# A change to a kernel

A Trainium2 kernel in raw Bass. Each change is traced through the code before it is run; then its result is given, and at the end why.

## The inputs

From the reference program:

~~~python
kernel_name = 'mk_audio_tower_d1_tok_audfeat256_r4_b17c08'
~~~

The reference program's inputs, by name, type and shape:

~~~text
x: float32 [32, 750, 64]
L0_tok_A_log: float32 [3, 64, 64]
L0_tok_D: float32 [3, 64]
L0_tok_W_dbc: float32 [3, 129, 64]
L0_tok_W_dt: float32 [3, 64, 1]
L0_tok_b_dt: float32 [3, 64]
L0_attn_Wqkv: float32 [192, 64]
L0_attn_bqkv: float32 [192]
L0_attn_Wproj: float32 [64, 64]
L0_attn_bproj: float32 [64]
L0_attn_temperature: float32 [1, 8, 1, 1]
L0_ffn_gate_w: float32 [64, 16]
L0_ffn_gate_b: float32 [16]
L0_ffn_w1: float32 [16, 64, 128]
L0_ffn_w2: float32 [16, 64, 128]
L0_ffn_w3: float32 [16, 128, 64]
~~~

## The kernel

This version passes the check below. Parts that the changes do not touch are left out, as marked.

~~~python
from contextlib import ExitStack
import concourse.bass as bass
from concourse import mybir
ALU = mybir.AluOpType
ACT = mybir.ActivationFunctionType
AXX = mybir.AxisListType.X
F32 = mybir.dt.float32
F32R = mybir.dt.float32r
BF16 = mybir.dt.bfloat16
I32 = mybir.dt.int32
BATCH, SEQ, C = 32, 750, 64
GROUPS, NB = 2, 8
NS = 64
LAYERS = 3
LEN = [750, 375, 187]
CW = [375, 375, 374]
NC = [16, 8, 4]
PEEL = 4
EXP_ZERO = -104.0
LN_EPS = 1e-5
H, D = 8, 8
NT = 187
TP = 94
TOK = 2 * TP
TILES = 2 * NB
QUARTERS = NB // 2
QC = 2 * TOK
QU = 8
QKVW = 216
SETUP_V = 2
NE, TOPK, HID = 16, 2, 128
QUAD = 288
FEATS = QUAD + 72
FT, FTN = 120, 3
NORM_EPS = 1e-12
BIG_NEG = -3.0e38
def program(nc, a, out):
    SCALE = float(D) ** 0.25
    with ExitStack() as ctx:
        def sb(name, shape, dt=F32):
            return ctx.enter_context(nc.sbuf_tensor(name, shape, dt))
        def sem(name):
            return ctx.enter_context(nc.semaphore(name))
        pairs = [ctx.enter_context(nc.psum_tensor(f"pair{i}", [128, 2, 512], F32)) for i in range(4)]
        bank = [pairs[i // 2][:, i % 2, :] for i in range(8)]
        x0 = sb("x0", [128, NB * 750])
        big = sb("big", [128, 24000])
        Bn, Cn = big[:, 0:6000], big[:, 6000:12000]
        delta, u = big[:, 12000:18000], big[:, 18000:24000]
        xl = [x0[:, :], big[:, 3000:6000], big[:, 9000:9000 + NB * 187]]
        tmp = sb("tmp", [128, 3256])
# ... lines 52 to 54 left out
        blocks = sb("blocks", [128, 128])
# ... lines 56 to 67 left out
        A = sb("A", [128, LAYERS, NS])
        AT = sb("AT", [64, LAYERS, 128])
# ... lines 70 to 95 left out
        fastblk = sb("fastblk", [128, 128])
        onehot = sb("onehot", [128, NS])
        count = sb("count", [1, 1], I32)
        Aslot = sb("Aslot", [128, NS])
        def two(at, n):
            return [tmp[:, at + n * j:at + n * j + n] for j in range(2)]
        eT, rT, uT, lT = (two(750 * k, 375) for k in range(4))
        bcT, gT = two(0, 750), two(1500, 750)
        dA, hT = two(0, 750), two(1500, 750)
        sel = tmp[:, 3000:3128]
        def pick(at, rows, n, count=2):
            return [big[0:rows, at + n * j:at + n * j + n] for j in range(count)]
        qF, kF = (([t.rearrange("p (u f) -> p u f", f=FEATS) for t in pick(at, TP, QU * FEATS)])
# ... lines 109 to 125 left out
        S = LAYERS
# ... lines 127 to 131 left out
        zeroed = sem("zeroed")
        setup_v = sem("setup_v")
        setup_a = sem("setup_a")
        x_in = sem("x_in")
        projz = [sem(f"projz{i}") for i in range(S)]
        proj = [sem(f"proj{i}") for i in range(S)]
        evac = [sem(f"evac{i}") for i in range(S)]
# ... lines 139 to 147 left out
        dec_v = [sem(f"dec_v{i}") for i in range(S)]
        dec_p = [sem(f"dec_p{i}") for i in range(S)]
        bcd = [sem(f"bcd{i}") for i in range(S)]
        gsum = [sem(f"gsum{i}") for i in range(S)]
        ug = [sem(f"ug{i}") for i in range(S)]
        y0 = [sem(f"y0{i}") for i in range(S)]
        seld = [sem(f"seld{i}") for i in range(S)]
        bcast = [sem(f"bcast{i}") for i in range(S)]
        decay = [sem(f"decay{i}") for i in range(S)]
        scan = [sem(f"scan{i}") for i in range(S)]
        hc = [sem(f"hc{i}") for i in range(S)]
        ysum = [sem(f"ysum{i}") for i in range(S)]
        pooled = sem("pooled")
# ... lines 161 to 184 left out
        out_v = sem("out_v")
# ... lines 186 to 204 left out
        PARAMS, LATER = 16 * len(first), 16 * len(later)
        KU = [n // 2 for n in NC]
        STEP = [3, 3, 5]
        DECV, DECP = 10, 3
        Q, LN = QUARTERS, 2 * QUARTERS
        NRV, NRA, GTN = 5, 3, 23
        FF = NE * 2
        FCH = QUARTERS
        def col(t, c, w):
            return t[:, bass.ds(c * w, w)]
        def wait_alone(eng, sem, value):
            eng.wait_ge(sem, value)
            eng.sem_inc(waited, 1)
        def over_slots(eng, skip, work):
            n = eng.value_load(count[0:1, 0:1], min_val=0, max_val=NS)
            with eng.Fori(0, PEEL) as s:
                with eng.If(n > s):
                    work(s)
                with eng.Else():
                    skip(s, 1)
            with eng.If(n > PEEL):
                with eng.Fori(PEEL, NS) as s:
                    work(s)
            with eng.Else():
                skip(PEEL, NS - PEEL)
            eng.nop()
        block = ctx.enter_context(nc.Block())
        @block.sync
        def _(sp):
            sp.sem_inc(out_d, 16)
            sp.dma_start(x0[:, :], a["x"][:, 0, :]).then_inc(x_in, 16)
            sp.wait_ge(zeroed, 2)
            for dst, src in later:
                sp.dma_start(dst, src).then_inc(later_in, 16)
            with sp.Fori(0, GROUPS) as g:
                with sp.If(g < 1):
                    sp.wait_ge(pooled, g * 3 + 1)
                    for i, name in enumerate(("w1", "w2")):
                        for k in range(2):
                            sp.dma_start(x0[64 * k:64 * k + 64, 2048 * i:2048 * i + 2048], a[name]).then_inc(staged, 16)
                    sp.wait_ge(split_v, 2)
                with sp.Else():
                    sp.nop()
                with sp.If(g < GROUPS - 1):
                    sp.wait_ge(pooled, g * 3 + 1)
                    sp.dma_start(x0[:, :], a["x"][:, 1, :]).then_inc(x_in, 16)
                with sp.Else():
                    sp.nop()
                with sp.Fori(0, FCH) as j:
                    sp.wait_ge(out_v, g * FCH + j + 2)
                    sp.dma_start(out[:, bass.ds((g * FCH + j) * 2, 2), :],
                                 resid[:, bass.ds(j * 2 * TOK, 2 * TOK)].rearrange("p (b t) -> p b t", b=2)[:, :, 0:NT]
                                 ).then_inc(out_d, 16)
            sp.wait_ge(out_d, 16 * (FCH * GROUPS + 1))
        @block.tensor
        def _(pe):
            for i in range(S):
                pe.sem_inc(gsum[i], 2)
                pe.sem_inc(bcast[i], KU[i])
            pe.sem_inc(at_p, 2)
            pe.sem_inc(down_p, 4)
            def scan_layer(g, l):
                n, w, U, x = NC[l], CW[l], KU[l], xl[l]
                if l:
                    wait_alone(pe, pooled, g * 3 + l)
                else:
                    wait_alone(pe, x_in, g * 16 + 16)
                with pe.Fori(0, n // 2) as i:
                    for k in range(2):
                        c = i * 2 + k
                        pe.wait_ge(relud[l], g * n + c + 1)
                        pe.matmul(bank[4 + k][:, 0:w], wZ[:, l, :], col(x, c, w), start=True, stop=True)\
                            .then_inc(projz[l], 1)
                        pe.wait_ge(evac[l], g * n + c + 1)
                        pe.matmul(bank[k][:, 0:w], wB[:, l, :], col(x, c, w), start=True, stop=True)
                        pe.matmul(bank[2 + k][:, 0:w], wC[:, l, :], col(x, c, w), start=True, stop=True)\
                            .then_inc(proj[l], 1)
                pe.wait_ge(dec_v[l], g * DECV + 2)
                pe.transpose(bank[6][:, 0:128], amax2[:, :, :].rearrange("p a n -> p (a n)"), ident[:, :])\
                    .then_inc(dec_p[l], 1)
                pe.wait_ge(dec_v[l], g * DECV + 5)
                pe.matmul(bank[6][:, 128:129], tri[:, :], slow[:, :], start=True, stop=True)
                pe.matmul(bank[6][0:1, 130:131], slow[0:64, :], ones64[:, :], start=True, stop=True)\
                    .then_inc(dec_p[l], 1)
                pe.wait_ge(dec_v[l], g * DECV + 9)
                pe.matmul(bank[6][:, 256:256 + NS], AT[:, l, :], onehot[0:64, :], start=True, stop=True)\
                    .then_inc(dec_p[l], 1)
                wait_alone(pe, dec_v[l], g * DECV + 10)
                with pe.Fori(0, U // 2) as i:
                    for k in range(2):
                        q = i * 2 + k
                        pe.wait_ge(bcd[l], g * U + q + 1)
                        pe.wait_ge(ug[l], g * U + q + 1)
                        for b in range(2):
                            mm = pe.matmul(pairs[2 + k][:, b, 0:w], fastblk[:, :], bcT[k][:, w * b:w * b + w],
                                           start=True, stop=True)
                        mm.then_inc(gsum[l], 1)
                wait_alone(pe, ug[l], g * U + U + 2)
                def work(s):
                    wait_alone(pe, seld[l], (g * NS + s) + 2)
                    with pe.Fori(0, U // 2) as i:
                        for k in range(2):
                            q = i * 2 + k
                            pe.wait_ge(hc[l], (g * NS + s) * U + q + 1)
                            for b in range(2):
                                pe.matmul(pairs[k][:, b, 0:w], sel, col(Bn, q * 2 + b, w), start=True, stop=True)
                            for b in range(2):
                                mm = pe.matmul(pairs[2 + k][:, b, 0:w], sel, col(Cn, q * 2 + b, w), start=True, stop=True)
                            mm.then_inc(bcast[l], 1)
                def skip(s, m):
                    pe.wait_ge(bcast[l], (g * NS + s) * U + U)
                    pe.sem_inc(bcast[l], m * U)
                over_slots(pe, skip, work)
            def attention(g):
                def center(r, m, dst):
                    pe.matmul(dst[:, 0:QC], centering[:, :], resid[:, QC * r:QC * r + QC], start=True, stop=True)\
                        .then_inc(cen_p, 1)
                def variance(r, m, dst):
                    pe.wait_ge(csq_a, g * LN + m + 1)
                    pe.matmul(dst[:, 0:QC], averaging[:, :], sqT[r % 2], start=True, stop=True).then_inc(var_p, 1)
                def project_qkv(r):
                    for i in range(4 * r, 4 * r + 4):
                        pe.wait_ge(qkv_v, g * TILES + i + 1)
                        pe.matmul(bank[i % 4][0:TP, 0:384], xn[r][:, TP * (i % 4):TP * (i % 4) + TP], wqkv[:, :],
                                  start=True, stop=True).then_inc(qkv_p, 1)
                def moments(n):
                    r = n // 2
# ... lines 332 to 359 left out
                def attend(n):
                    pe.wait_ge(kv_v, g * NB + n + 3)
                    pe.wait_ge(qt_a, g * FTN * NB + FTN * n + FTN + 2)
                    pe.wait_ge(att_v, g * NB + n + 1)
                    for k in range(2):
                        for f in range(FTN):
                            for b in range(2):
                                mm = pe.matmul(bank[4 + n % 2][64 * b:64 * b + 64, TOK * k:TOK * k + TOK],
                                               kvm[n % 2][:, k, FTN * b + f, :], qT[n % 2][:, f, TOK * b:TOK * b + TOK],
                                               start=(f == 0), stop=(f == FTN - 1))
                    mm.then_inc(at_p, 1)
                def project(r):
                    pe.wait_ge(att_v, g * NB + 2 * r + 4)
                    pe.wait_ge(lo_v, (g * Q + r) * 2) if r else None
                    pe.matmul(bank[6][:, 0:QC], wproj[:, :], attT[r % 2], start=True, stop=True).then_inc(pr_p, 1)
                def gates(r):
                    for t in range(4):
                        mm = pe.matmul(bank[6][0:TP, 2 * NE * t:2 * NE * t + 2 * NE], xn[Q + r][:, TP * t:TP * t + TP],
                                       gatew[:, :], start=True, stop=True)
                    mm.then_inc(gt_p, 1)
                def duplicate(r, b, dst):
                    for k in range(2):
                        mm = pe.matmul(dst[64 * k:64 * k + 64, 0:QC], ident[:, 64 * b:64 * b + 64], xn[Q + r],
                                       start=True, stop=True)
                    mm.then_inc(dup_p, 1)
                def dispatch_transposed(r):
                    pe.wait_ge(gt_v, (g * Q + r) * GTN + GTN)
                    for t in range(4):
                        mm = pe.transpose(dispatchT[:, TP * t:TP * t + TP],
                                          d3[:, r % 2, 2 * t:2 * t + 2, :].rearrange("p b e -> p (b e)"),
                                          identb[0:TP, 0:TP])
                    mm.then_inc(dt_p, 1)
                pe.wait_ge(later_in, LATER)
                pe.wait_ge(pooled, g * 3 + 3)
                for r in range(0, Q, 2):
                    for i in (r, r + 1):
                        pe.wait_ge(xn_v, g * LN + i - 1) if r else None
                        center(i, i, bank[4 + i % 2])
                    if r:
# ... lines 399 to 435 left out
            def experts(g):
                pe.wait_ge(split_v, 2)
                wait_alone(pe, dt_a, g * Q + Q)
                with pe.Fori(0, FCH) as j:
# ... lines 440 to 442 left out
                    def up(e, b, hi, lo, dst, signal):
                        cols = slice(HID * e, HID * e + HID)
                        pe.matmul(dst, hi[:, cols], xj[b], start=True, stop=False)
                        pe.matmul(dst, lo[:, cols], xj[b], start=False, stop=True).then_inc(signal, 1)
                    def down(e):
                        for b in range(2):
                            i = 2 * e + b
                            pe.wait_ge(hid_v, step0 + i + 3)
                            pe.matmul(bank[6][64 * b:64 * b + 64, 0:2 * TOK], w3[:, e, :], hidT[i % 4],
                                      start=(e == 0), stop=(e == NE - 1)).then_inc(down_p, 1)
                    for e in range(NE):
# ... lines 454 to 456 left out
                        for b in range(2):
                            pe.wait_ge(sd_v, step0 + 2 * e + b + 1)
                            c = NE * b + e
                            pe.matmul(bank[4 + b][:, 0:2 * TOK], dsel[:, c:c + 1].to_broadcast([96, 128]), dj,
                                      start=True, stop=True).then_inc(dw_p, 1)
                        for b in range(2):
                            pe.wait_ge(hid_v, step0 + 2 * e + b + 1)
                            up(e, b, w2h, w2l, bank[2 + b][:, 0:2 * TOK], h2_p)
                        if e == 1:
                            pe.wait_ge(out_v, g * FCH + j + 1)
                        if e:
                            down(e - 1)
                    down(NE - 1)
            pe.wait_ge(params_in, PARAMS)
            pe.wait_ge(setup_v, SETUP_V)
            with pe.Fori(0, GROUPS) as g:
                pe.wait_ge(out_v, g * FCH + 1)
                for l in range(S):
                    scan_layer(g, l)
                attention(g)
                experts(g)
        @block.scalar
        def _(act):
# ... lines 480 to 485 left out
            def scan_layer(g, l):
                n, w, U = NC[l], CW[l], KU[l]
                act.preload_act_table_set("natural_log_exp_and_others")
                with act.Fori(0, n // 2) as i:
                    for k in range(2):
                        c = i * 2 + k
                        act.wait_ge(projz[l], g * n + c + 1)
                        act.wait_ge(corr[l], g * n + c + 1)
                        act.activation(eT[k][:, 0:w], bank[4 + k][:, 0:w], ACT.Abs, bias=bdt[:, l:l + 1])\
                            .then_inc(absd[l], 1)
                        wait_alone(act, proj[l], g * n + c + 1)
                        act.activation(col(Bn, c, w), bank[k][:, 0:w], ACT.Copy)
                        act.activation(col(Cn, c, w), bank[2 + k][:, 0:w], ACT.Copy).then_inc(evac[l], 1)
                        act.wait_ge(absd[l], g * n + c + 1)
                        act.wait_ge(dlt[l], g * n + c + 1)
                        act.activation(eT[k][:, 0:w], eT[k][:, 0:w], ACT.Exp, scale=-1.0).then_inc(expd[l], 1)
                        act.wait_ge(expd[l], g * n + c + 1)
                        act.activation(lT[k][:, 0:w], eT[k][:, 0:w], ACT.Ln, bias=1.0).then_inc(lnd[l], 1)
                act.wait_ge(dec_v[l], g * DECV + 10)
                wait_alone(act, y0[l], g * U + U)
                def work(s):
                    wait_alone(act, bcast[l], (g * NS + s) * U + U)
                    act.activation(sel, blocks[:, :], ACT.Copy, scale=onehot[:, bass.ds(s, 1)]).then_inc(seld[l], 1)
                    with act.Fori(0, U // 2) as i:
                        for k in range(2):
                            q = i * 2 + k
                            wait_alone(act, scan[l], ((g * NS + s) * U + q + 1) * STEP[l])
                            act.activation(dA[k][:, 0:2 * w], col(delta, q, 2 * w), ACT.Exp,
                                           scale=Aslot[:, bass.ds(s, 1)]).then_inc(decay[l], 1)
                def skip(s, m):
                    act.wait_ge(decay[l], (g * NS + s) * U + 2)
                    act.sem_inc(seld[l], m)
                    act.sem_inc(decay[l], m * U)
                over_slots(act, skip, work)
            def attention(g):
                def squares(r, m, src):
                    act.wait_ge(cen_p, g * LN + m + 1)
                    act.activation(sqT[r % 2], src[:, 0:QC], ACT.Square).then_inc(csq_a, 1)
                def deviation(r, m, src):
                    act.wait_ge(var_p, g * LN + m + 1)
                    act.activation(xn[m], src[:, 0:QC], ACT.Ln, bias=eps[:, :]).then_inc(dev_a, 1)
                    act.wait_ge(dev_a, (g * LN + m) * 2 + 1)
                    act.activation(xn[m], xn[m], ACT.Exp, scale=-0.5).then_inc(dev_a, 1)
                def qk_squares(r):
                    act.wait_ge(qkv_v, g * TILES + 4 * r + 8)
                    act.wait_ge(nrm_v, (g * Q + r - 1) * NRV + 1) if r else None
                    act.activation(sq.rearrange("p (u k c) -> p u k c", k=2, c=64),
                                   qkv[:, QU * r:QU * r + QU, 0:144].rearrange("p u (k c) -> p u k c", k=2)[:, :, :, 0:64],
                                   ACT.Square).then_inc(nrm_a, 1)
                def qk_norms(r):
                    act.wait_ge(nrm_v, (g * Q + r) * NRV + 2)
                    act.activation(norm[r], norm[r], ACT.Ln).then_inc(nrm_a, 1)
                    act.wait_ge(nrm_a, (g * Q + r) * NRA + 2)
                    act.activation(norm[r], norm[r], ACT.Exp, scale=-0.5).then_inc(nrm_a, 1)
                def linear(r):
                    act.wait_ge(nrm_v, (g * Q + r) * NRV + NRV)
                    act.wait_ge(ones_g, g + 1)
                    units = slice(QU * r, QU * r + QU)
                    act.wait_ge(qt_p, (g * NB + 2 * r - 2) * FTN) if r > 1 else None
                    act.activation(qF[r % 2][:, :, QUAD:FEATS], qkv[:, units, 0:72], ACT.Copy).then_inc(lin_a, 1)
                    act.wait_ge(kv_p, g * NB + 2 * r - 2) if r > 1 else None
                    act.activation(kF[r % 2][:, :, QUAD:FEATS], qkv[:, units, 72:144], ACT.Copy).then_inc(lin_a, 1)
                def q_features(n):
                    act.wait_ge(at_p, g * NB + n + 1)
                    for f in range(FTN):
                        t = FTN * n + f
                        act.wait_ge(qt_p, g * FTN * NB + t + 1)
                        act.activation(qT[n % 2][:, f, :], bank[2 + t % 2][0:FT, 0:QC], ACT.Copy).then_inc(qt_a, 1)
                def reciprocal(n):
                    r = n // 2
                    act.wait_ge(pr_p, g * Q + r - 1) if r > 1 else None
                    act.wait_ge(at_p, g * NB + n + 3)
                    dst = attT[r % 2][:, TOK * (n % 2):TOK * (n % 2) + TOK]
                    act.activation(dst, bank[4 + n % 2][:, TOK:2 * TOK], ACT.Ln).then_inc(rec_a, 1)
                    act.wait_ge(rec_a, (g * NB + n) * 2 + 1)
                    act.activation(dst, dst, ACT.Exp, scale=-1.0).then_inc(rec_a, 1)
                def high(r, b, src):
                    act.wait_ge(dup_p, (g * Q + r) * 2 + b + 1)
                    act.activation(xs[:, b, QC * r:QC * r + QC], src[:, 0:QC], ACT.Copy).then_inc(hi_a, 1)
                def dispatch_transposed(r):
                    act.wait_ge(dt_p, g * Q + r + 1)
                    act.activation(d3T[:, QC * r:QC * r + QC], dispatchT, ACT.Copy)\
                        .then_inc(dt_a, 1)
# ... lines 569 to 611 left out
            def experts(g):
                act.preload_act_table(ACT.Silu)
                with act.Fori(0, FCH) as j:
                    step0 = (g * FCH + j) * FF
                    for i in range(FF):
                        act.wait_ge(h1_p, step0 + i + 1)
                        act.wait_ge(sd_v, step0 + i + 1)
                        act.activation(sT[i % 2], bank[i % 2][:, 0:2 * TOK], ACT.Silu).then_inc(silu_a, 1)
# ... lines 620 to 632 left out
        def _(v):
# ... lines 634 to 673 left out
            def split_experts():
                v.wait_ge(staged, 64)
                v.tensor_copy(w1h[:, :], x0[:, 0:2048])
                v.tensor_copy(w2h[:, :], x0[:, 2048:4096]).then_inc(split_v, 1)
                v.wait_ge(split_v, 1)
                v.tensor_tensor(w1l[:, :], x0[:, 0:2048], w1h[:, :].bitcast(F32), ALU.subtract)
                v.tensor_tensor(w2l[:, :], x0[:, 2048:4096], w2h[:, :].bitcast(F32), ALU.subtract).then_inc(split_v, 1)
            def scan_layer(g, l):
                n, w, U, x = NC[l], CW[l], KU[l], xl[l]
                def relu(c, k):
                    v.wait_ge(absd[l], g * n + c + 1)
                    v.tensor_scalar(rT[k][:, 0:w], bank[4 + k][:, 0:w], bdt[:, l:l + 1], 0.0, ALU.add, ALU.max)\
                        .then_inc(relud[l], 1)
# ... lines 687 to 706 left out
                def then(ins, last=True):
                    if last:
                        step[0] += 1
                        ins.then_inc(dec_v[l], 1)
                        v.wait_ge(dec_v[l], g * DECV + step[0])
# ... lines 712 to 724 left out
                v.wait_ge(dec_p[l], g * DECP + 3)
                v.tensor_copy(Aslot[:, :], bank[6][:, 256:256 + NS]).then_inc(dec_v[l], 1)
                assert step[0] == DECV - 1
                with v.Fori(0, U // 2) as i:
                    for k in range(2):
                        q = i * 2 + k
                        v.wait_ge(gsum[l], g * U + q + 3)
                        v.tensor_tensor(gT[k][:, 0:2 * w].rearrange("p (b t) -> p b t", b=2), pairs[2 + k][:, :, 0:w],
                                        col(u, q, 2 * w).rearrange("p (b t) -> p b t", b=2), ALU.mult).then_inc(ug[l], 1)
                        v.wait_ge(ug[l], g * U + q + 3)
                        y = col(x, q, 2 * w)
                        v.scalar_tensor_tensor(y, y, dskip[:, l:l + 1], gT[k][:, 0:2 * w], ALU.mult, ALU.add)\
                            .then_inc(y0[l], 1)
                def work(s):
                    with v.Fori(0, U // 2) as i:
                        for k in range(2):
                            q = i * 2 + k
                            unit = (g * NS + s) * U + q
                            h = hT[k]
                            v.wait_ge(bcast[l], unit + 1 + U)
                            bu = pairs[k][:, :, 0:w]
                            v.tensor_tensor(bu, bu, col(u, q, 2 * w).rearrange("p (b t) -> p b t", b=2), ALU.mult)\
                                .then_inc(scan[l], 1)
                            v.wait_ge(decay[l], unit + 3)
                            v.wait_ge(ysum[l], unit + 1)
                            parts = STEP[l] - 1
                            m = 2 * w // parts
                            for p in range(parts):
                                v.wait_ge(scan[l], (unit + 2) * STEP[l] + (1 + p if l == 0 else 1))
                                b, off = divmod(p * m, w)
                                first = h[:, p * m - 1:p * m] if l == 0 and p else 0.0
                                v.tensor_tensor_scan(h[:, p * m:p * m + m], dA[k][:, p * m:p * m + m],
                                                     pairs[k][:, b, off:off + m], first, ALU.mult, ALU.add)\
                                    .then_inc(scan[l], 1)
                            v.wait_ge(scan[l], (unit + 3) * STEP[l])
                            h2 = h[:, 0:2 * w].rearrange("p (b t) -> p b t", b=2)
                            v.tensor_tensor(h2, h2, pairs[2 + k][:, :, 0:w], ALU.mult).then_inc(hc[l], 1)
                def skip(s, m):
                    v.wait_ge(hc[l], (g * NS + s) * U + 2)
                    v.sem_inc(scan[l], m * U * STEP[l])
                    v.sem_inc(hc[l], m * U)
                over_slots(v, skip, work)
                v.wait_ge(ysum[l], (g + 1) * NS * U + 2)
                v.wait_ge(y0[l], g * U + U)
                if l < S - 1:
                    L2 = LEN[l + 1]
                    y = x.rearrange("p (b t) -> p b t", b=NB)[:, :, 0:2 * L2].rearrange("p b (t k) -> p b t k", k=2)
                    v.tensor_tensor(xl[l + 1].rearrange("p (b t) -> p b t", b=NB), y[:, :, :, 0], y[:, :, :, 1], ALU.add)\
                        .then_inc(pooled, 1)
                else:
                    v.wait_ge(out_d, g * FCH * 16 + 16)
                    v.tensor_copy(resid[:, :].rearrange("p (b t) -> p b t", b=NB)[:, :, 0:NT],
                                  x.rearrange("p (b t) -> p b t", b=NB)).then_inc(pooled, 1)
            def bc(t, m):
                return t.unsqueeze(len(t.shape)).to_broadcast(list(t.shape) + [m])
            def over(t, m, at):
                shape = list(t.shape)
                shape.insert(at, m)
                return t.unsqueeze(at).to_broadcast(shape)
            def attention(g):
                def normalize(r, m, src):
                    v.wait_ge(dev_a, (g * LN + m) * 2 + 2)
                    v.tensor_tensor(xn[m], src[:, 0:QC], xn[m], ALU.mult).then_inc(xn_v, 1)
                def qkv_bias(r):
                    for i in range(4 * r, 4 * r + 4):
                        v.wait_ge(qkv_p, g * TILES + i + 1)
                        dst = qkv[:, 2 * i:2 * i + 2, :].rearrange("p b (k c) -> p b k c", c=72)[:, :, :, 0:64]
                        v.tensor_tensor(dst, bank[i % 4][0:TP, 0:384].rearrange("p (b k c) -> p b k c", b=2, k=3),
                                        bqkv[0:TP, :].rearrange("p (b k c) -> p b k c", b=2, k=3), ALU.add)\
                            .then_inc(qkv_v, 1)
                def norm_step(r, i, ins):
                    ins.then_inc(nrm_v, 1)
                    v.wait_ge(nrm_v, (g * Q + r) * NRV + i)
                def qk_sums(r):
                    v.wait_ge(nrm_a, (g * Q + r) * NRA + 1)
                    norm_step(r, 1, v.tensor_reduce(norm[r].rearrange("p u h -> p (u h)"),
                                                    sq.rearrange("p (n d) -> p n d", d=D), AXX, ALU.add))
                    norm_step(r, 2, v.tensor_tensor(norm[r], norm[r], over(floor[0:TP, :], QU, 1), ALU.max))
                def heads(r, at):
                    return qkv[:, QU * r:QU * r + QU, at:at + 64].rearrange("p u (h d) -> p u h d", d=D)
                def qk_scale(r):
                    v.wait_ge(nrm_a, (g * Q + r) * NRA + 3)
                    norm_step(r, 3, v.tensor_tensor(norm[r], norm[r], over(fscale[0:TP, :], QU, 1), ALU.mult))
                    norm_step(r, 4, v.tensor_tensor(heads(r, 72), heads(r, 72), bc(norm[r][:, :, 8:16], D), ALU.mult))
                    norm_step(r, 5, v.tensor_tensor(heads(r, 0), heads(r, 0), bc(norm[r][:, :, 0:8], D), ALU.mult))
                def q_products(r):
                    v.wait_ge(qt_p, (g * NB + 2 * r - 2) * FTN) if r > 1 else None
                    products(v, qF[r % 2], heads(r, 0)).then_inc(qf_v, 1)
                def moments(n):
                    v.wait_ge(kv_p, g * NB + n + 1)
                    v.wait_ge(at_p, g * NB + n + 1)
                    src = bank[n % 2][0:FT, 0:2 * FTN * 65].rearrange("p (f c) -> p f c", c=65)
                    v.tensor_tensor(kvm[n % 2][:, 0], src[:, :, 1:65], featw[:, :, :], ALU.mult)
                    v.tensor_tensor(kvm[n % 2][:, 1], src[:, :, 0:1].to_broadcast([FT, 2 * FTN, 64]), featw[:, :, :],
                                    ALU.mult).then_inc(kv_v, 1)
                def attend(n):
                    v.wait_ge(rec_a, (g * NB + n) * 2 + 2)
                    dst = attT[n // 2 % 2][:, TOK * (n % 2):TOK * (n % 2) + TOK]
                    v.tensor_tensor(dst, bank[4 + n % 2][:, 0:TOK], dst, ALU.mult).then_inc(att_v, 1)
                def low(r, b, src):
                    v.wait_ge(hi_a, (g * Q + r) * 2 + b + 1)
                    dst = xs[64:128, b, QC * r:QC * r + QC]
                    v.tensor_tensor(dst, src[64:128, 0:QC], dst.bitcast(F32), ALU.subtract).then_inc(lo_v, 1)
# ... lines 828 to 872 left out
                def then(ins):
                    step[0] += 1
                    ins.then_inc(gt_v, 1)
                    v.wait_ge(gt_v, (g * Q + r) * GTN + step[0])
# ... lines 877 to 882 left out
                def first_of(src, top, dst):
                    then(v.tensor_tensor(eq, src, bc(top, NE), ALU.is_equal))
                    then(v.tensor_tensor(eq, eq, over(ridx[0:TP, :], QU, 1), ALU.mult))
                    then(v.tensor_reduce(first, eq, AXX, ALU.max))
                    then(v.tensor_tensor(dst, eq, bc(first, NE), ALU.is_equal))
# ... lines 888 to 893 left out
                def finish():
                    v.wait_ge(gt_a, g * Q + r + 1)
                    then(v.tensor_tensor(lg, lg, mask, ALU.mult))
                    then(v.tensor_reduce(den, lg, AXX, ALU.add))
                    then(v.reciprocal(den, den))
                    then(v.tensor_tensor(lg, lg, bc(den, NE), ALU.mult))
                    then(v.tensor_copy(d[:, :, 0:16], lg))
                    then(v.tensor_tensor(lg, lg, d[:, :, 0:16], ALU.subtract))
                    then(v.tensor_copy(d[:, :, 16:32], lg))
                    then(v.tensor_tensor(lg, lg, d[:, :, 16:32], ALU.subtract))
                    v.tensor_copy(d[:, :, 32:48], lg).then_inc(gt_v, 1)
                    assert step[0] == GTN - 1
# ... lines 906 to 933 left out
        def _(pool):
            for i in range(S):
                pool.sem_inc(ysum[i], 2)
            def scan_layer(g, l):
                n, w, U, x = NC[l], CW[l], KU[l], xl[l]
                with pool.Fori(0, n // 2) as i:
                    for k in range(2):
                        c = i * 2 + k
                        wait_alone(pool, expd[l], g * n + c + 1)
                        pool.tensor_scalar(uT[k][:, 0:w], eT[k][:, 0:w], 1.0, 1.0, ALU.mult, ALU.add).then_inc(onep[l], 1)
                        pool.wait_ge(relud[l], g * n + c + 3)
                        pool.wait_ge(lnd[l], g * n + c + 1)
                        pool.tensor_tensor(lT[k][:, 0:w], lT[k][:, 0:w], rT[k][:, 0:w], ALU.add).then_inc(wsum[l], 1)
                wait_alone(pool, dlt[l], g * n + n + 2)
                with pool.Fori(0, U // 2) as i:
                    for k in range(2):
                        q = i * 2 + k
                        pool.wait_ge(gsum[l], g * U + q + 1)
                        pool.tensor_tensor(bcT[k][:, 0:2 * w], col(Bn, q, 2 * w), col(Cn, q, 2 * w), ALU.mult)\
                            .then_inc(bcd[l], 1)
                wait_alone(pool, dec_v[l], g * DECV + 10)
                def work(s):
                    with pool.Fori(0, U // 2) as i:
                        for k in range(2):
                            q = i * 2 + k
                            unit = (g * NS + s) * U + q
                            pool.wait_ge(hc[l], unit + 3)
                            pool.wait_ge(ysum[l], unit + 2)
                            y = col(x, q, 2 * w)
                            pool.tensor_tensor(y, y, hT[k][:, 0:2 * w], ALU.add).then_inc(ysum[l], 1)
                def skip(s, m):
                    pool.wait_ge(ysum[l], (g * NS + s) * U + 2)
                    pool.sem_inc(ysum[l], m * U)
                over_slots(pool, skip, work)
            def attention(g):
                wait_alone(pool, pooled, g * 3 + 3)
                pool.memset(qkv[:, :, 64:72], 1.0)
                pool.memset(qkv[:, :, 136:144], 1.0).then_inc(ones_g, 1)
                for r in range(Q):
                    k4 = qkv[:, QU * r:QU * r + QU, 72:136].rearrange("p u (h d) -> p u h d", d=D)
                    pool.wait_ge(nrm_v, (g * Q + r) * NRV + 4)
                    if r > 1:
                        pool.wait_ge(kv_p, g * NB + 2 * r - 2)
                    products(pool, kF[r % 2], k4).then_inc(kf_g, 1)
            with pool.Fori(0, GROUPS) as g:
                for l in range(S):
                    scan_layer(g, l)
                attention(g)
def products(eng, dst, t):
    at = 0
    for k in range(D):
        m = D - k
        ins = eng.tensor_tensor(dst[:, :, at:at + H * m].rearrange("p u (h d) -> p u h d", d=m),
                                t[:, :, :, 0:m], t[:, :, :, k:D], ALU.mult)
        at += H * m
    return ins
def shape_constants():
# ... lines 991 to 995 left out
    def put(row, head, weight):
        featw[row, 8 * head:8 * head + 8] = weight
# ... lines 998 to 1013 left out
    tri[:64] = np.tile((n[:, None] < n[None, :]).astype(f), (1, 2))
    return {
        "ident": np.eye(128, dtype=f), "blocks": (half[:, None] == half[None, :]).astype(f), "tri": tri,
        "slotno": np.tile(np.arange(NS, dtype=f), (128, 1)), "ridx": np.tile(np.arange(NE, 0, -1, dtype=f), (128, 1)),
        "featw": np.tile(featw.reshape(FTN, FT, 64).transpose(1, 0, 2), (1, 2, 1)),
        "dsel": dsel.reshape(6 * NE, 2 * NE),
        "floor": np.tile(np.array([NORM_EPS ** 2 / D ** 0.5] * 8 + [NORM_EPS ** 2] * 8, f), (128, 1)),
# ... lines 1021 to 1023 left out
def laid_out(i):
    import numpy as np
    i = {k: np.asarray(x) for k, x in i.items()}
    def rows(x, n=128):
        return np.tile(x.reshape(1, -1), (n, 1))
# ... lines 1029 to 1031 left out
    a = {
# ... lines 1033 to 1035 left out
        "alog": np.tile(alog.transpose(1, 0, 2), (2, 1, 1)),
        "alogT": np.tile(alog.transpose(2, 0, 1), (1, 1, 2)),
        "dskip": np.tile(i["L0_tok_D"].T, (2, 1)), "bdt": np.tile(i["L0_tok_b_dt"].T, (2, 1)),
        "wqkv": i["L0_attn_Wqkv"].T, "bqkv": rows(np.tile(i["L0_attn_bqkv"], 2)),
        "wproj": i["L0_attn_Wproj"].T, "bproj": np.tile(i["L0_attn_bproj"][:, None], (2, 1)),
# ... lines 1041 to 1046 left out
def kernel(**inputs):
# ... lines 1048 to 1052 left out
    a = {k[3:]: nc.dram_tensor(k, x.shape, mybir.dt.from_np(x.dtype), kind="ExternalInput").ap()
         for k, x in arrays.items()}
    out = nc.dram_tensor("out", (128, 16, NT), F32, kind="ExternalOutput").ap()
# ... lines 1056 to 1060 left out
~~~

## The check

Each version is built for the chip and then run in the instruction-level simulator with its race detector on. The run must end, and the outputs must be finite and agree with the reference within bounds. A version can fail by a data race, a semaphore race, a deadlock, NaN or inf, wrong values, a read of memory that it has not written, or a refusal by the build. The simulator fills memory that was never written with NaN and refuses most reads of bytes that still belong to an earlier tile.

## Change 1, to the kernel above

~~~diff
--- before.py
+++ after.py
@@ -102,7 +102,7 @@
         eT, rT, uT, lT = (two(750 * k, 375) for k in range(4))
         bcT, gT = two(0, 750), two(1500, 750)
         dA, hT = two(0, 750), two(1500, 750)
-        sel = tmp[:, 3000:3128]
+        sel = two(3000, 128)
         def pick(at, rows, n, count=2):
             return [big[0:rows, at + n * j:at + n * j + n] for j in range(count)]
         qF, kF = (([t.rearrange("p (u f) -> p u f", f=FEATS) for t in pick(at, TP, QU * FEATS)])
@@ -205,6 +205,8 @@
         PARAMS, LATER = 16 * len(first), 16 * len(later)
         KU = [n // 2 for n in NC]
         STEP = [3, 3, 5]
+        PARTS = 4
+        POOLED = 2 * PARTS + 1
         DECV, DECP = 10, 3
         Q, LN = QUARTERS, 2 * QUARTERS
         NRV, NRA, GTN = 5, 3, 23
@@ -217,14 +219,17 @@
             eng.sem_inc(waited, 1)
         def over_slots(eng, skip, work):
             n = eng.value_load(count[0:1, 0:1], min_val=0, max_val=NS)
-            with eng.Fori(0, PEEL) as s:
-                with eng.If(n > s):
-                    work(s)
-                with eng.Else():
-                    skip(s, 1)
+            with eng.Fori(0, PEEL // 2) as i:
+                for k in range(2):
+                    s = i * 2 + k
+                    with eng.If(n > s):
+                        work(s, k)
+                    with eng.Else():
+                        skip(s, 1)
             with eng.If(n > PEEL):
-                with eng.Fori(PEEL, NS) as s:
-                    work(s)
+                with eng.Fori(PEEL // 2, NS // 2) as i:
+                    for k in range(2):
+                        work(i * 2 + k, k)
             with eng.Else():
                 skip(PEEL, NS - PEEL)
             eng.nop()
@@ -232,13 +237,17 @@
         @block.sync
         def _(sp):
             sp.sem_inc(out_d, 16)
-            sp.dma_start(x0[:, :], a["x"][:, 0, :]).then_inc(x_in, 16)
+            def load(g):
+                with sp.Fori(0, NC[0]) as c:
+                    sp.dma_start(x0[:, bass.ds(c * CW[0], CW[0])], a["x"][:, g, bass.ds(c * CW[0], CW[0])])\
+                        .then_inc(x_in, 16)
+            load(0)
             sp.wait_ge(zeroed, 2)
             for dst, src in later:
                 sp.dma_start(dst, src).then_inc(later_in, 16)
             with sp.Fori(0, GROUPS) as g:
                 with sp.If(g < 1):
-                    sp.wait_ge(pooled, g * 3 + 1)
+                    sp.wait_ge(pooled, g * POOLED + PARTS)
                     for i, name in enumerate(("w1", "w2")):
                         for k in range(2):
                             sp.dma_start(x0[64 * k:64 * k + 64, 2048 * i:2048 * i + 2048], a[name]).then_inc(staged, 16)
@@ -246,8 +255,8 @@
                 with sp.Else():
                     sp.nop()
                 with sp.If(g < GROUPS - 1):
-                    sp.wait_ge(pooled, g * 3 + 1)
-                    sp.dma_start(x0[:, :], a["x"][:, 1, :]).then_inc(x_in, 16)
+                    wait_alone(sp, pooled, g * POOLED + PARTS)
+                    load(1)
                 with sp.Else():
                     sp.nop()
                 with sp.Fori(0, FCH) as j:
@@ -260,18 +269,19 @@
         def _(pe):
             for i in range(S):
                 pe.sem_inc(gsum[i], 2)
-                pe.sem_inc(bcast[i], KU[i])
+                pe.sem_inc(bcast[i], 2 * KU[i])
             pe.sem_inc(at_p, 2)
             pe.sem_inc(down_p, 4)
             def scan_layer(g, l):
                 n, w, U, x = NC[l], CW[l], KU[l], xl[l]
-                if l:
-                    wait_alone(pe, pooled, g * 3 + l)
-                else:
-                    wait_alone(pe, x_in, g * 16 + 16)
                 with pe.Fori(0, n // 2) as i:
+                    if l:
+                        m = PARTS * 2 // n
+                        wait_alone(pe, pooled, g * POOLED + i * m + (PARTS * (l - 1) + m))
                     for k in range(2):
                         c = i * 2 + k
+                        if l == 0:
+                            wait_alone(pe, x_in, (g * n + c) * 16 + 16)
                         pe.wait_ge(relud[l], g * n + c + 1)
                         pe.matmul(bank[4 + k][:, 0:w], wZ[:, l, :], col(x, c, w), start=True, stop=True)\
                             .then_inc(projz[l], 1)
@@ -286,33 +296,40 @@
                 pe.matmul(bank[6][:, 128:129], tri[:, :], slow[:, :], start=True, stop=True)
                 pe.matmul(bank[6][0:1, 130:131], slow[0:64, :], ones64[:, :], start=True, stop=True)\
                     .then_inc(dec_p[l], 1)
+                def fast_sum(q, k):
+                    pe.wait_ge(bcd[l], g * U + q + 1)
+                    pe.wait_ge(ug[l], g * U + q + 1)
+                    for b in range(2):
+                        mm = pe.matmul(pairs[2 + k][:, b, 0:w], fastblk[:, :], bcT[k][:, w * b:w * b + w],
+                                       start=True, stop=True)
+                    mm.then_inc(gsum[l], 1)
+                pe.wait_ge(dec_v[l], g * DECV + 6)
+                fast_sum(0, 0)
                 pe.wait_ge(dec_v[l], g * DECV + 9)
                 pe.matmul(bank[6][:, 256:256 + NS], AT[:, l, :], onehot[0:64, :], start=True, stop=True)\
                     .then_inc(dec_p[l], 1)
                 wait_alone(pe, dec_v[l], g * DECV + 10)
-                with pe.Fori(0, U // 2) as i:
-                    for k in range(2):
-                        q = i * 2 + k
-                        pe.wait_ge(bcd[l], g * U + q + 1)
-                        pe.wait_ge(ug[l], g * U + q + 1)
-                        for b in range(2):
-                            mm = pe.matmul(pairs[2 + k][:, b, 0:w], fastblk[:, :], bcT[k][:, w * b:w * b + w],
-                                           start=True, stop=True)
-                        mm.then_inc(gsum[l], 1)
+                fast_sum(1, 1)
+                if U > 2:
+                    with pe.Fori(1, U // 2) as i:
+                        for k in range(2):
+                            fast_sum(i * 2 + k, k)
                 wait_alone(pe, ug[l], g * U + U + 2)
-                def work(s):
+                def work(s, j):
                     wait_alone(pe, seld[l], (g * NS + s) + 2)
                     with pe.Fori(0, U // 2) as i:
                         for k in range(2):
                             q = i * 2 + k
-                            pe.wait_ge(hc[l], (g * NS + s) * U + q + 1)
+                            unit = (g * NS + s) * U + q
+                            pe.wait_ge(scan[l], (unit - k) * STEP[l] + 2 + (STEP[l] - 1) * (k + 1))
                             for b in range(2):
-                                pe.matmul(pairs[k][:, b, 0:w], sel, col(Bn, q * 2 + b, w), start=True, stop=True)
+                                pe.matmul(pairs[k][:, b, 0:w], sel[j], col(Bn, q * 2 + b, w), start=True, stop=True)
+                            pe.wait_ge(hc[l], unit + 1)
                             for b in range(2):
-                                mm = pe.matmul(pairs[2 + k][:, b, 0:w], sel, col(Cn, q * 2 + b, w), start=True, stop=True)
+                                mm = pe.matmul(pairs[2 + k][:, b, 0:w], sel[j], col(Cn, q * 2 + b, w), start=True, stop=True)
                             mm.then_inc(bcast[l], 1)
                 def skip(s, m):
-                    pe.wait_ge(bcast[l], (g * NS + s) * U + U)
+                    pe.wait_ge(bcast[l], (g * NS + s) * U + 2 * U)
                     pe.sem_inc(bcast[l], m * U)
                 over_slots(pe, skip, work)
             def attention(g):
@@ -390,7 +407,7 @@
                                           identb[0:TP, 0:TP])
                     mm.then_inc(dt_p, 1)
                 pe.wait_ge(later_in, LATER)
-                pe.wait_ge(pooled, g * 3 + 3)
+                pe.wait_ge(pooled, g * POOLED + POOLED)
                 for r in range(0, Q, 2):
                     for i in (r, r + 1):
                         pe.wait_ge(xn_v, g * LN + i - 1) if r else None
@@ -470,7 +487,7 @@
             pe.wait_ge(params_in, PARAMS)
             pe.wait_ge(setup_v, SETUP_V)
             with pe.Fori(0, GROUPS) as g:
-                pe.wait_ge(out_v, g * FCH + 1)
+                wait_alone(pe, out_v, g * FCH + 1)
                 for l in range(S):
                     scan_layer(g, l)
                 attention(g)
@@ -503,13 +520,13 @@
                         act.activation(lT[k][:, 0:w], eT[k][:, 0:w], ACT.Ln, bias=1.0).then_inc(lnd[l], 1)
                 act.wait_ge(dec_v[l], g * DECV + 10)
                 wait_alone(act, y0[l], g * U + U)
-                def work(s):
+                def work(s, j):
                     wait_alone(act, bcast[l], (g * NS + s) * U + U)
-                    act.activation(sel, blocks[:, :], ACT.Copy, scale=onehot[:, bass.ds(s, 1)]).then_inc(seld[l], 1)
+                    act.activation(sel[j], blocks[:, :], ACT.Copy, scale=onehot[:, bass.ds(s, 1)]).then_inc(seld[l], 1)
                     with act.Fori(0, U // 2) as i:
                         for k in range(2):
                             q = i * 2 + k
-                            wait_alone(act, scan[l], ((g * NS + s) * U + q + 1) * STEP[l])
+                            wait_alone(act, scan[l], ((g * NS + s) * U + q - k) * STEP[l] + 2 + (STEP[l] - 1) * (k + 1))
                             act.activation(dA[k][:, 0:2 * w], col(delta, q, 2 * w), ACT.Exp,
                                            scale=Aslot[:, bass.ds(s, 1)]).then_inc(decay[l], 1)
                 def skip(s, m):
@@ -735,28 +752,29 @@
                         y = col(x, q, 2 * w)
                         v.scalar_tensor_tensor(y, y, dskip[:, l:l + 1], gT[k][:, 0:2 * w], ALU.mult, ALU.add)\
                             .then_inc(y0[l], 1)
-                def work(s):
+                def work(s, j):
+                    parts = STEP[l] - 1
+                    m = 2 * w // parts
                     with v.Fori(0, U // 2) as i:
+                        unit = (g * NS + s) * U + i * 2
                         for k in range(2):
-                            q = i * 2 + k
-                            unit = (g * NS + s) * U + q
+                            v.wait_ge(bcast[l], unit + (k + 1 + 2 * U))
+                            bu = pairs[k][:, :, 0:w]
+                            uq = col(u, i * 2 + k, 2 * w).rearrange("p (b t) -> p b t", b=2)
+                            v.tensor_tensor(bu, bu, uq, ALU.mult).then_inc(scan[l], 1)
+                        for k in range(2):
                             h = hT[k]
-                            v.wait_ge(bcast[l], unit + 1 + U)
-                            bu = pairs[k][:, :, 0:w]
-                            v.tensor_tensor(bu, bu, col(u, q, 2 * w).rearrange("p (b t) -> p b t", b=2), ALU.mult)\
-                                .then_inc(scan[l], 1)
-                            v.wait_ge(decay[l], unit + 3)
-                            v.wait_ge(ysum[l], unit + 1)
-                            parts = STEP[l] - 1
-                            m = 2 * w // parts
+                            v.wait_ge(decay[l], unit + (k + 3))
+                            v.wait_ge(ysum[l], unit + (k + 1))
+                            counted = (unit + 2) * STEP[l] + (2 + parts * k)
                             for p in range(parts):
-                                v.wait_ge(scan[l], (unit + 2) * STEP[l] + (1 + p if l == 0 else 1))
+                                v.wait_ge(scan[l], counted + (p if l == 0 else 0))
                                 b, off = divmod(p * m, w)
                                 first = h[:, p * m - 1:p * m] if l == 0 and p else 0.0
                                 v.tensor_tensor_scan(h[:, p * m:p * m + m], dA[k][:, p * m:p * m + m],
                                                      pairs[k][:, b, off:off + m], first, ALU.mult, ALU.add)\
                                     .then_inc(scan[l], 1)
-                            v.wait_ge(scan[l], (unit + 3) * STEP[l])
+                            v.wait_ge(scan[l], counted + parts)
                             h2 = h[:, 0:2 * w].rearrange("p (b t) -> p b t", b=2)
                             v.tensor_tensor(h2, h2, pairs[2 + k][:, :, 0:w], ALU.mult).then_inc(hc[l], 1)
                 def skip(s, m):
@@ -769,8 +787,10 @@
                 if l < S - 1:
                     L2 = LEN[l + 1]
                     y = x.rearrange("p (b t) -> p b t", b=NB)[:, :, 0:2 * L2].rearrange("p b (t k) -> p b t k", k=2)
-                    v.tensor_tensor(xl[l + 1].rearrange("p (b t) -> p b t", b=NB), y[:, :, :, 0], y[:, :, :, 1], ALU.add)\
-                        .then_inc(pooled, 1)
+                    for b in range(0, NB, NB // PARTS):
+                        items = slice(b, b + NB // PARTS)
+                        v.tensor_tensor(xl[l + 1].rearrange("p (b t) -> p b t", b=NB)[:, items],
+                                        y[:, items, :, 0], y[:, items, :, 1], ALU.add).then_inc(pooled, 1)
                 else:
                     v.wait_ge(out_d, g * FCH * 16 + 16)
                     v.tensor_copy(resid[:, :].rearrange("p (b t) -> p b t", b=NB)[:, :, 0:NT],
@@ -952,7 +972,7 @@
                         pool.tensor_tensor(bcT[k][:, 0:2 * w], col(Bn, q, 2 * w), col(Cn, q, 2 * w), ALU.mult)\
                             .then_inc(bcd[l], 1)
                 wait_alone(pool, dec_v[l], g * DECV + 10)
-                def work(s):
+                def work(s, j):
                     with pool.Fori(0, U // 2) as i:
                         for k in range(2):
                             q = i * 2 + k
@@ -966,7 +986,7 @@
                     pool.sem_inc(ysum[l], m * U)
                 over_slots(pool, skip, work)
             def attention(g):
-                wait_alone(pool, pooled, g * 3 + 3)
+                wait_alone(pool, pooled, g * POOLED + POOLED)
                 pool.memset(qkv[:, :, 64:72], 1.0)
                 pool.memset(qkv[:, :, 136:144], 1.0).then_inc(ones_g, 1)
                 for r in range(Q):
~~~

### Trace

1. Hunks in order.
- `sel` becomes two buffers, `tmp[:, 3000:3128]` and `tmp[:, 3128:3256]`.
- New constants `PARTS = 4`, `POOLED = 9`.
- `over_slots` runs slots in pairs and passes `k` to `work`.
- SP: the load of `x0` becomes 16 DMAs of 375 columns in a `Fori`, each `.then_inc(x_in, 16)`.
- SP: `pooled` waits become `g * POOLED + PARTS`; `load(1)`.
- PE: `bcast` preset `2 * KU`; per-chunk waits on `x_in`, per-part waits on `pooled`.
- PE: `fast_sum(0, 0)` moves ahead of the `AT` matmul, behind `dec_v >= g*10 + 6` (`pairs[2]`, banks 4 and 5); `work` gains a `scan` wait; `skip` waits `+ 2 * U`.
- PE: attention waits `pooled >= 9g + 9`; the `out_v` wait becomes `wait_alone`.
- ACT: writes `sel[j]`; new `scan` threshold before `dA[k]`.
- DVE: both `bu` products first, then scans; new `bcast` and `scan` values.
- DVE: pooling add cut into 4 parts, each incrementing `pooled`.
- Pool: signature and the `pooled` wait.

2. `sel`. `tmp` is `[128, 3256]`, and 3000 + 2·128 = 3256, so `sel[1]` ends on the last column. ACT writes `sel[j]` and increments `seld`; PE reads after `seld >= g*NS + s + 2`, unchanged. Can ACT overwrite `sel[j]` while PE reads slot s−2? ACT waits `bcast >= (g*NS+s)*U + U`. With preset 2U this needs (s−1)·U increments, so slots up to s−2 are complete. For s = 0, 1 the preset meets it and the two buffers differ. Closed by that wait.

3. `x_in`. The writer:
`sp.dma_start(x0[:, bass.ds(c * CW[0], CW[0])], ...).then_inc(x_in, 16)` inside `sp.Fori(0, NC[0])`. No wait stands in the loop, so SP can issue all 16 DMAs back to back on one semaphore. Columns: c = 0 is 0:375, c = 7 is 2625:3000, c = 15 is 5625:6000, which fills `x0` (8·750 = 6000).
The reader: `wait_alone(pe, x_in, (g * n + c) * 16 + 16)` with n = 16, then `pe.matmul(bank[4 + k][:, 0:w], wZ[:, l, :], col(x, c, w), ...)`.
Values for g = 0: c = 0 waits 16, c = 1 waits 32, c = 7 waits 128, c = 15 waits 256. For g = 1: 272 up to 512. Totals: 256 per group, so no wait is out of reach.

4. Does `x_in >= 16` mean that chunk 0 has landed? The Trainium skill, "DMA: Bandwidth & Descriptors", states that a DMA is spread over up to 16 engines that finish independently, each adding 1 after its own data. It warns that with two DMAs in flight on one semaphore, the later DMA's early engines can fill the count before the earlier DMA is complete, and that completion is not first-in-first-out per issuing engine. A 128-partition transfer uses all 16 engines. So 16 can be made of 15 increments from chunk 0 and 1 from chunk 1, while one engine's 8 partitions of chunk 0 are outstanding. The same holds for every threshold from 16 to 240; only 256 needs all increments.
Does another line close it? The next wait, `relud[l] >= g*n + c + 1`, concerns reuse of `bank[4 + k]`; `relud` is raised by DVE after `absd`, which follows `projz`, all downstream of these matmuls. `params_in` and `setup_v` come from other transfers and from setup, and `out_v` comes from DVE. None separates DMA c from DMA c+1. In the passing version one DMA per group fed `x_in`, so 16 and 32 each had one source. Here the first wait of layer 0, group 0 can be met by increments of different DMAs: a semaphore race, with the read of `col(x, 0, 375)` unordered behind it.

5. `pooled`. DVE increments 4 (l = 0), 4 (l = 1), 1 (l = 2): 9 per group. Layer 1: n = 8, m = 1, trip i waits 9g + i + 1 and reads 750 columns, items 2i and 2i+1, written by part i. Layer 2: n = 4, m = 2, waits 9g + 6 and 9g + 8; trip 0 reads columns 0:748 = 4·187, parts 0 and 1. Coverage matches.
Does an early start of layer 1 overwrite what pooling still uses? Pooling for l = 0 reads `x0` and writes `big[3000:6000]`; layer 1 evacuates `Bn` into 0:3000 and `Cn` into 6000:9000, disjoint. Pooling for l = 1 reads `big[3000:6000]` and writes 9000:10496; layer 2 writes `Bn` 0:1496 and `Cn` 6000:7496, also disjoint. SP overwrites `x0` after `pooled >= 9g + 4`, all four readers done.

6. `scan` counting. The base 2·STEP follows from the passing waits; the preset line is left out. For l = 0 (STEP 3, parts 2), pair at unit 0: start 6, `bu0` 7, `bu1` 8, scans of k = 0 give 9, 10, scans of k = 1 give 11, 12. `counted` is 8 for k = 0 (waits 8, 9, then 10) and 10 for k = 1 (10, 11, then 12). Each pair adds 2·STEP, so `skip` still balances.
PE and ACT for the pair at unit 2 wait 2·3 + 2 + 2(k+1) = 10 and 12: the previous pair's scans of the same k, last readers of `pairs[k]` and `dA[k]`. For unit 0 the values are 4 and 6, met by the base. For STEP 5, unit 2: 16 and 20; the previous pair starts at 10, products reach 12, scans 16 and 20. All agree.
`bcast` on DVE: unit + k + 1 + 2U matches the new preset. `hc >= unit + 1` now guards only `pairs[2 + k]`, whose last reader increments `hc`. PE unit 2 needs scans of unit 0 only, which DVE reaches after `bcast` for units 0 and 1; no cycle forms.

7. `fast_sum(0, 0)`. It writes banks 4 and 5 while the decision work uses `bank[6]`; `fast_sum(1, 1)` writes banks 6 and 7 only after `dec_v >= g*10 + 10`, the `Aslot` copy. Earlier readers of banks 4 and 5 are covered through `bcd`, which Pool raises after `dlt >= g*n + n + 2`. Which DVE step writes `fastblk` is in lines left out. U = 8, 4, 2 gives `gsum` U increments; the `U > 2` guard handles l = 2.

8. `over_slots` still visits slots 0 to 3 and 4 to 63, with `k` equal to the slot's parity, so alternation of `sel` holds across the peel boundary.

9. Weighing. Steps 2, 5, 6 and 8 close; step 7 leaves one unseen writer, met later in the run. The fault of step 4 stands at PE's first wait of the first layer and follows from the loop having no wait between DMAs. The unordered read of `x0` comes after that wait and is its consequence. The forecast is a semaphore race on `x_in`, with a data race on `x0` as the second possibility.

Verdict before the run: it fails with a semaphore race (chance of passing: 7 in 100).

### Result

The version failed with a semaphore race.

~~~text
SemaphoreRace: PE (I-203) waits for semaphore $108 x_in >= 16, which can be met by SP (I-64) (incremented it to 16) and also by SP (I-64) (incremented it to 256): on hardware the wait may pass after either.
~~~

## Trying a fix

Step 4 found this fault. Its chunk-overlap race on `x_in` is the message's: PE (I-203) needs 16, but SP (I-64), the looped load, supplies the counts from 16 to 256 with nothing ordering one transfer behind another. The repair tried here orders those increments.

~~~diff
--- before.py
+++ after.py
@@ -238,6 +238,8 @@
         def _(sp):
             sp.sem_inc(out_d, 16)
+            sp.sem_inc(x_in, 16)
             def load(g):
                 with sp.Fori(0, NC[0]) as c:
+                    sp.wait_ge(x_in, (c + g * NC[0]) * 16 + 16)
                     sp.dma_start(x0[:, bass.ds(c * CW[0], CW[0])], a["x"][:, g, bass.ds(c * CW[0], CW[0])])\
                         .then_inc(x_in, 16)
@@ -282,5 +284,5 @@
                         c = i * 2 + k
                         if l == 0:
-                            wait_alone(pe, x_in, (g * n + c) * 16 + 16)
+                            wait_alone(pe, x_in, (g * n + c) * 16 + 32)
                         pe.wait_ge(relud[l], g * n + c + 1)
                         pe.matmul(bank[4 + k][:, 0:w], wZ[:, l, :], col(x, c, w), start=True, stop=True)\
~~~

SP now issues chunk c only after every earlier chunk has landed, so each later increment is ordered after those that PE counted. With the preset of 16, SP waits 16 to 256 and then 272 to 512, while PE waits 32 to 272 and then 288 to 528; all are reachable. The chunked load stays. The risks are an unprinted use of `x_in` and a second race in the reordered scan that the first message hid. Chance of passing: 77 in 100.

The patched version passed the check.

The pass confirms that the order between chunks removes the report; it does not test the preset of 16 alone, and the patched version was not run on a chip. The patch cures the fault but adds more order than needed: the 16 loads of a group no longer overlap one another, and the `later` loads are issued only once 15 chunks have landed. One semaphore per chunk would let those transfers be in flight together; that version was not run.

## Why change 1 failed

The deciding rule is in the Trainium skill, "DMA: Bandwidth & Descriptors": the engines of a DMA add their increments independently, so a partial count on a semaphore shared by DMAs in flight proves no single transfer. Before the change one DMA per group fed `x_in`, and group 1's load followed `pooled`. A chip could be harmed too; that page reports stale partitions measured on trn2, though this kernel was not run there.

The trace in hindsight. The forecast was right, and step 4 decided it. Step 6 rested on presets of `scan` and `hc` in left-out lines, step 7 on the unseen writer of `fastblk` and on where `dlt` is raised. The patched version keeps the early `fast_sum(0, 0)`, the two `sel` buffers, the new `scan` thresholds and the split pooling, so the check does not object to them; that settles nothing about the chip. The unordered read of `x0`, named second, is closed in the patched version, since each wait of PE now implies that its chunk has landed.

To carry over. When one load is cut into several DMAs so that a reader can start early, check that each partial wait is on a semaphore fed by only one DMA in flight; on a shared semaphore with several in flight and nothing ordering one transfer behind another, only the total of all issued DMAs means that the data has landed.
